# A change to a kernel

A Trainium2 kernel in Tile. Each change is traced through the code before it is run; then its result is given, and at the end why.

## The inputs

From the reference program:

~~~python
kernel_name = 'mk_decoder_preln_d1_seqx_r4_683c66'
~~~

The reference program's inputs, by name, type and shape:

~~~text
x: float32 [32, 128, 256]
ctx_1024: float32 [32, 128, 256]
L0_attn_Wq: float32 [256, 256]
L0_attn_bq: float32 [256]
L0_attn_Wk: float32 [256, 256]
L0_attn_bk: float32 [256]
L0_attn_Wv: float32 [256, 256]
L0_attn_bv: float32 [256]
L0_attn_Wo: float32 [256, 256]
L0_attn_bo: float32 [256]
L0_xattn_Wq: float32 [256, 256]
L0_xattn_Wk: float32 [256, 256]
L0_xattn_Wv: float32 [256, 256]
L0_ffn_w1_w: float32 [1024, 256]
L0_ffn_w1_s: float32 [1024]
L0_ffn_w2_w: float32 [1024, 256]
L0_ffn_w2_s: float32 [1024]
L0_ffn_h1_w: float32 [1024, 1024]
L0_ffn_h1_s: float32 [1024]
L0_ffn_h2_w: float32 [1024, 1024]
L0_ffn_h2_s: float32 [1024]
L0_ffn_w3_w: float32 [256, 1024]
L0_ffn_w3_s: float32 [256]
~~~

## The kernel

This version passes the check below.

~~~python
from contextlib import ExitStack
import concourse.bass as bass
import concourse.tile as tile
from concourse import mybir
from concourse.bass import ts
from concourse.masks import make_identity, make_upper_triangular
from concourse._compat import with_exitstack
F32 = mybir.dt.float32
I32 = mybir.dt.int32
F32R = mybir.dt.float32r
AF = mybir.ActivationFunctionType
ALU = mybir.AluOpType
AX = mybir.AxisListType
PSUM = bass.MemoryType.PSUM
P = 128
B, S, D = 32, 128, 256
H, HD = 16, 16
HID = 1024
DC = D // P
HC = HID // P
NB = 4
TB = NB * S
NBLK = B // NB
NPAIR = B // 2
SKEW = 3
G = 4
VW = 2 * HD
LN_EPS = 1e-5
ATTN_EPS = 1e-6
A_TAGS = {"xna", "xTa", "e", "r", "ka", "qa2", "at0", "at1", "fa", "oa", "oT"}
ORDERED = {getattr(mybir.EngineType, n) for n in ("PE", "Activation", "DVE", "Pool")}
NEWTON = 3
RSQRT_SEED = 1597463007.0
FFN_SLICES = (
    [(m, k, HID) for m in (0, 1) for k in range(DC)]
    + [(m, k, HID) for m in (2, 3) for k in range(HC)]
    + [(4, k, D) for k in range(HC)]
)
QK_SCALE = 0.25
@with_exitstack
def decoder_block_kernel(
    ctx: ExitStack,
    tc: tile.TileContext,
    x: bass.AP,
    ctxT: bass.AP,
    wattn: bass.AP,
    w1T: bass.AP,
    w2T: bass.AP,
    h1T: bass.AP,
    h2T: bass.AP,
    w3T: bass.AP,
    cols: bass.AP,
    rows: bass.AP,
    out: bass.AP,
):
    nc = tc.nc
    const = ctx.enter_context(tc.tile_pool(name="const", bufs=1))
    xpool = ctx.enter_context(tc.tile_pool(name="xpool", bufs=1))
    tiny = ctx.enter_context(tc.tile_pool(name="tiny", bufs=1))
    small = ctx.enter_context(tc.tile_pool(name="small", bufs=4))
    col = const.tile([P, cols.shape[1]], F32, name="col")
    flags = const.tile([P, 2 * len(FFN_SLICES)], F32, name="flags")
    ident = const.tile([P, P], F32, name="ident")
    make_identity(nc, ident)
    causal = const.tile([P, P], F32, name="causal")
    make_upper_triangular(nc, causal, val=1.0, diag=True)
    warm = tiny.tile([P, 1], F32, name="warm")
    nc.vector.memset(warm, 0.0)
    nc.scalar.activation(warm, warm, AF.Exp)
    nc.scalar.dma_start(out=col, in_=cols)
    C_PAR, C_PARS, C_BQ, C_BK, C_W1, C_W2, C_H1, C_H2 = 0, 2, 4, 6, 8, 16, 24, 32
    row = const.tile([P, 3, D], F32, name="row")
    xs = [xpool.tile([P, 2, D], F32, tag=f"x{n}", name=f"x{n}") for n in range(NPAIR)]
    def batch(b):
        return xs[b // 2][:, b % 2, :]
    W1, W2, H1 = (
        const.tile([P, w.shape[0] // P, w.shape[1]], F32R, name=n) for n, w in (("W1", w1T), ("W2", w2T), ("H1", h1T))
    )
    nc.gpsimd.memset(flags, 0.0)
    nmean3 = tiny.tile([P, B], F32, name="nmean3")
    rstd3 = tiny.tile([P, B], F32, name="rstd3")
    def load(n, dst):
        which, k, width = FFN_SLICES[n]
        nc.gpsimd.dma_start(out=dst[:, k, :], in_=(w1T, w2T, h1T, h2T, w3T)[which][ts(k, P), :])
    def again(raws, n):
        which, k, width = FFN_SLICES[n]
        pieces = []
        for h in range(0, width, TB):
            cols = slice(h, min(h + TB, width))
            raw = raws()[:, : cols.stop - h]
            nc.sync.dma_start(out=raw, in_=(w1T, w2T, h1T, h2T, w3T)[which][ts(k, P), cols])
            pieces.append((raw, cols))
        return n, pieces
    def test(dst, n, pieces):
        for raw, cols in pieces:
            flag = 2 * n + cols.start // TB
            nc.vector.scalar_tensor_tensor(
                raw, raw, 1.0, dst[:, FFN_SLICES[n][1], cols].bitcast(F32), ALU.mult, ALU.not_equal,
                accum_out=flags[:, flag : flag + 1],
            )
    def pair_stats(n, nmean, rstd):
        mv = small.tile([P, 2, 2], F32, tag="mv", name="mv")
        for j in range(2):
            st = small.tile([P, 6], F32, tag="st", name="st")
            nc.vector.bn_stats(out=st, in_=xs[n][:, j, :])
            nc.vector.bn_aggr(out=mv[:, j, :], in_=st)
        nc.vector.tensor_scalar(nmean, mv[:, :, 0], -1.0, None, ALU.mult)
        v = small.tile([P, 2], F32, tag="v", name="v")
        nc.vector.tensor_scalar(v, mv[:, :, 1], LN_EPS, None, ALU.add)
        nc.vector.tensor_scalar(rstd.bitcast(I32), v.bitcast(I32), -0.5, RSQRT_SEED, ALU.mult, ALU.add)
        hv = small.tile([P, 2], F32, tag="hv", name="hv")
        nc.vector.tensor_scalar(hv, v, -0.5, None, ALU.mult)
        t = small.tile([P, 2], F32, tag="t", name="t")
        for _ in range(NEWTON):
            nc.gpsimd.tensor_tensor(t, rstd, rstd, ALU.mult)
            nc.gpsimd.tensor_tensor(t, t, hv, ALU.mult)
            nc.gpsimd.tensor_scalar(t, t, 1.5, None, ALU.add)
            nc.gpsimd.tensor_tensor(rstd, rstd, t, ALU.mult)
    X_TAGS = [f"r{i}" for i in range(4)]
    S_TAGS = [f"r{i}" for i in range(4, 20)]
    G_TAGS = X_TAGS + ["r20"] + [f"l{i}" for i in range(11)]
    hid, psum = {}, {}
    def ffn_bank(name):
        return psum["pool"].tile([P, TB], F32, tag=psum["tag"], name=name)
    def temporary(tag, name, bufs, width=TB):
        return hid["r"].tile([P, width], F32, tag=tag, name=name, bufs=bufs)
    def split(t, name, tags, engine=nc.gpsimd):
        high, low = (
            hid[tag[0]].tile([P, TB], F32R, tag=tag, name=f"{name}{part}", bufs=1)
            for tag, part in zip(tags, "hl")
        )
        (engine.copy if engine is nc.scalar else engine.tensor_copy)(high, t)
        nc.vector.tensor_tensor(low, t, high.bitcast(F32), ALU.subtract)
        return high, low
    def ffn_input(blk, res):
        xns = []
        for j in range(NB):
            b = blk * NB + j
            xn = temporary("xn", "xn", 4, D)
            nc.vector.tensor_scalar(
                xn, batch(b), nmean3[:, b : b + 1], rstd3[:, b : b + 1], ALU.add, ALU.mult
            )
            xns.append(xn)
        pts = []
        for c in range(DC):
            pt = ffn_bank("pt")
            for j in range(NB):
                nc.tensor.transpose(pt[:, ts(j, S)], xns[j][:, ts(c, P)], ident)
            pts.append(pt)
        yield
        for c in range(DC):
            res.append(split(pts[c], "x", X_TAGS[2 * c : 2 * c + 2], nc.scalar))
    def hidden(w, src, c):
        pp = ffn_bank("ph")
        for k, parts in enumerate(src):
            for part in range(2):
                nc.tensor.matmul(
                    pp,
                    lhsT=w[:, k, ts(c, P)],
                    rhs=parts[part],
                    start=(k == 0 and part == 0),
                    stop=(k == len(src) - 1 and part == 1),
                )
        return pp
    def ffn_gate(src, c, res):
        one, two = hidden(W1, src, c), hidden(W2, src, c)
        yield
        sil = temporary("sil", "sil", 2)
        nc.scalar.activation(sil, one, AF.Silu, scale=col[:, C_W1 + c : C_W1 + c + 1])
        t = temporary("h", "hs", 3)
        nc.vector.scalar_tensor_tensor(t, two, col[:, C_W2 + c : C_W2 + c + 1], sil, ALU.mult, ALU.mult)
        res.append(split(t, "s", S_TAGS[2 * c : 2 * c + 2]))
    def ffn_gelu(w, src, c, c_scale, tags, res):
        pp = hidden(w, src, c)
        yield
        t = temporary("h", "hg", 3)
        nc.scalar.activation(t, pp, AF.Gelu, scale=col[:, c_scale + c : c_scale + c + 1])
        res.append(split(t, "g", tags[2 * c : 2 * c + 2]))
    def whole(parts):
        for _ in parts:
            pass
    late = [n for n, (which, _, _) in enumerate(FFN_SLICES) if which > 2]
    edge = ctx.enter_context(tc.tile_pool(name="edge", bufs=1, side="right"))
    edge.tile([P, 120], F32, name="edge")
    right, left, ffn = ctx.enter_context(ExitStack()), ExitStack(), ctx.enter_context(ExitStack())
    with left, tc.manual_schedule(engines=ORDERED):
        def pool(stack, name, bufs, **kw):
            return stack.enter_context(tc.tile_pool(name=name, bufs=bufs, **kw))
        wb, att_b = pool(left, "wb", 1, side="left"), pool(left, "att_b", 2, side="left")
        wa, att_a = pool(right, "wa", 1, side="right"), pool(right, "att_a", 2, side="right")
        stages = pool(right, "stages", 2, side="right")
        ps_s = pool(left, "ps_s", 1, space=PSUM)
        ps_m = pool(left, "ps_m", 4, space=PSUM)
        psum.update(pool=ps_m, tag="m")
        def buffer(shape, dtype, tag, name, **kw):
            side = att_a if tag in A_TAGS else att_b
            return side.tile(shape, dtype, tag=tag, name=name, **kw)
        WA = wa.tile([P, 4, DC, D], F32, name="WA")
        WB = wb.tile([P, 3, DC, D], F32, name="WB")
        loads = iter(range(NPAIR))
        def load_x(count):
            for _, n in zip(range(count), loads):
                nc.sync.dma_start(out=xs[n], in_=x[2 * n : 2 * n + 2].rearrange("b s d -> s b d"))
        def load_w(queue, n):
            queue.dma_start(
                out=WA[:, n] if n < 4 else WB[:, n - 4], in_=wattn[n].rearrange("(c p) o -> p c o", p=P)
            )
        cT0 = buffer([P, DC, 2 * S], F32, tag="cT", name="cT")
        load_x(1)
        load_w(nc.scalar, 6)
        nc.sync.dma_start(out=cT0, in_=ctxT[:, : 2 * S].rearrange("(c p) t -> p c t", p=P))
        load_w(nc.scalar, 5)
        load_w(nc.sync, 0)
        load_w(nc.scalar, 1)
        load_x(1)
        load_w(nc.sync, 2)
        nc.sync.dma_start(out=row, in_=rows.partition_broadcast(P))
        load_w(nc.sync, 3)
        load_x(2)
        load_w(nc.sync, 4)
        load_x(NPAIR)
        WQ, WK, WV, WO = (WA[:, n] for n in range(4))
        XQ, XK, XV = (WB[:, n] for n in range(3))
        va, vb = (
            [side.tile([P, 2, H, VW], F32, name=f"{name}{n}") for n in range(2)]
            for side, name in ((wa, "va"), (wb, "vb"))
        )
        zs = [wb.tile([P, G, 32], F32, name=f"z{n}") for n in range(2)]
        sel = tiny.tile([P, 4], F32, name="sel")
        ones = wb.tile([P, P], F32R, name="ones")
        def fill(v):
            nc.gpsimd.memset(v[:, :, :, HD:], 1.0)
        def constants():
            for z in zs:
                nc.gpsimd.memset(z, 0.0)
            nc.vector.tensor_reduce(
                sel, ident.rearrange("p (g u i) -> p i g u", g=G, i=4)[:, :, :, 0:2], AX.XY, ALU.add
            )
            nc.vector.tensor_scalar(ones, ident, 0.0, 1.0, ALU.mult, ALU.add)
        def bank(name):
            return ps_m.tile([P, 4, S], F32, tag="m", name=name)
        def scores_banks(name):
            return [ps_s.tile([P, 2, 4, S], F32, tag=f"s{u}", name=f"{name}{u}") for u in range(2)]
        def normed_pair(n, nmean, rstd, tag):
            xns = []
            for j in range(2):
                xn = buffer([P, D], F32, tag=tag, name=tag, bufs=4)
                nc.gpsimd.tensor_scalar(
                    xn, xs[n][:, j, :], nmean[:, j : j + 1], rstd[:, j : j + 1], ALU.add, ALU.mult
                )
                xns.append(xn)
            return xns
        def transposed_pair(xns, tag):
            pt = bank("pt").rearrange("p a s -> p (a s)").rearrange("p (c j s) -> p c j s", c=DC, j=2)
            for j in range(2):
                for c in range(DC):
                    nc.tensor.transpose(pt[:, c, j, :], xns[j][:, ts(c, P)], ident)
            xT = buffer([P, DC, 2 * S], F32, tag=tag, name=tag, bufs=1)
            nc.scalar.copy(xT.rearrange("p c t -> p (c t)"), pt.rearrange("p c j s -> p (c j s)"))
            return xT
        def project(w, src):
            pp = bank("pp").rearrange("p a s -> p (a s)").rearrange("p (c t) -> p c t", c=DC)
            for c in range(DC):
                for d in range(DC):
                    nc.tensor.matmul(
                        pp[:, c, :], lhsT=w[:, d, ts(c, P)], rhs=src[:, d, :], start=(d == 0), stop=(d == DC - 1)
                    )
            return pp
        def token_major(pp, w, src):
            for d in range(DC):
                nc.tensor.matmul(pp, lhsT=src[:, d, :], rhs=w[:, d, :], start=(d == 0), stop=(d == DC - 1))
            return pp
        def values(w, src):
            pp = bank("pv").rearrange("p a s -> p (a s)").rearrange("p (j o) -> p j o", j=2)
            for j in range(2):
                token_major(pp[:, j, :], w, src[:, :, ts(j, S)])
            return pp.rearrange("p j (h e) -> p j h e", e=HD)
        def masked(src, c0, tag):
            two = buffer([P, DC, 2, 2 * S], F32, tag=tag, name=tag)
            for par in range(2):
                nc.gpsimd.tensor_scalar(
                    two[:, :, par, :], src, col[:, c0 + par : c0 + par + 1], 0.0, ALU.mult, ALU.add
                )
            return two
        def scores(sc, loaded, streamed, j, c, start, stop):
            for g in range(G):
                nc.tensor.matmul(
                    sc[g // 2][:, g % 2, 2 * c : 2 * c + 2, :],
                    lhsT=loaded[32 * g : 32 * g + 32, c, ts(j, S)],
                    rhs=streamed[32 * g : 32 * g + 32, c, :, ts(j, S)],
                    start=start,
                    stop=stop,
                )
        def weighted(weights, v, tag):
            pf = bank("pf")
            for i in range(4):
                for g in range(G):
                    nc.tensor.matmul(
                        pf[32 * g : 32 * g + 32, i, :],
                        lhsT=v[:, 4 * i + g, :],
                        rhs=weights[g // 2][:, g % 2, i, :],
                        start=True,
                        stop=True,
                    )
            f = buffer([P, 4, S], F32, tag=tag, name=tag)
            nc.scalar.copy(f, pf)
            return f
        def divided(f, add, tag):
            po = bank("po")
            for i in range(4):
                nc.tensor.transpose(po[:, i, :], f[:, i, :], ident)
            po = po.rearrange("p i (g w) -> p (i g) w", w=VW)
            rden = small.tile([P, H], F32, tag="rden", name="rden", bufs=2)
            if add:
                nc.vector.tensor_scalar(rden, po[:, :, HD], add, None, ALU.add)
                nc.vector.reciprocal(rden, rden)
            else:
                nc.vector.reciprocal(rden, po[:, :, HD])
            o = buffer([P, D], F32, tag=tag, name=tag)
            nc.vector.tensor_tensor(
                o.rearrange("p (h e) -> p h e", e=HD),
                po[:, :, 0:HD],
                rden.unsqueeze(2).to_broadcast([P, H, HD]),
                ALU.mult,
            )
            return o
        def pair_scalars():
            return (
                small.tile([P, 2], F32, tag="nmean", name="nmean"),
                small.tile([P, 2], F32, tag="rstd", name="rstd"),
            )
        A = [dict() for _ in range(NPAIR)]
        def a_norm(m):
            scal = pair_scalars()
            pair_stats(m, *scal)
            A[m]["xn"] = normed_pair(m, *scal, "xna")
        def a_bias(m):
            for j in range(2):
                nc.gpsimd.tensor_tensor(xs[m][:, j, :], xs[m][:, j, :], row[:, 1, :], ALU.add)
        def a_transpose(m):
            A[m]["xT"] = transposed_pair(A[m].pop("xn"), "xTa")
        def phi(pp, c0, tag=None):
            e = buffer([P, DC, 2 * S], F32, tag="e", name="e", bufs=1)
            r = buffer([P, DC, 2 * S], F32, tag="r", name="r", bufs=1)
            for c in range(DC):
                nc.scalar.activation(e[:, c, :], pp[:, c, :], AF.Exp, bias=col[:, c0 + c : c0 + c + 1])
            for c in range(DC):
                nc.scalar.activation(r[:, c, :], pp[:, c, :], AF.Relu, bias=col[:, c0 + c : c0 + c + 1])
            t = buffer([P, DC, 2 * S], F32, tag=tag, name=tag) if tag else e
            nc.vector.scalar_tensor_tensor(t, e, 1.0, r, ALU.min, ALU.add)
            return t
        def a_keys(m):
            A[m]["k"] = phi(project(WK, A[m]["xT"]), C_BK, "ka")
        def a_queries(m):
            A[m]["q"] = masked(phi(project(WQ, A[m]["xT"]), C_BQ), C_PAR, "qa2")
        def a_values(m):
            A[m]["v"] = v = va[m % 2]
            nc.vector.tensor_tensor(
                v[:, :, :, 0:HD],
                values(WV, A[m].pop("xT")),
                row[:, 0, :].rearrange("p (h e) -> p h e", e=HD).unsqueeze(1).to_broadcast([P, 2, H, HD]),
                ALU.add,
            )
        def a_scores(m, j):
            sc = scores_banks("sa")
            for c in range(DC):
                scores(sc, A[m]["k"], A[m]["q"], j, c, True, True)
            A[m]["w", j] = weights = []
            for u in range(2):
                at = buffer([P, 2, 4, S], F32, tag=f"at{u}", name="at", bufs=1)
                nc.vector.tensor_tensor(
                    at.rearrange("p g i s -> p (g i) s"),
                    sc[u].rearrange("p g i s -> p (g i) s"),
                    causal.unsqueeze(1).to_broadcast([P, 8, S]),
                    ALU.mult,
                )
                weights.append(at)
        def a_weighted(m, j):
            A[m]["f", j] = weighted(A[m].pop(("w", j)), A[m]["v"][:, j], "fa")
        def a_divide(m, j):
            A[m]["o", j] = divided(A[m].pop(("f", j)), ATTN_EPS, "oa")
        def a_turn(m, j):
            pt = bank("pot").rearrange("p a s -> p (a s)")[:, : DC * S]
            o = A[m].pop(("o", j))
            for c in range(DC):
                nc.tensor.transpose(pt[:, ts(c, P)], o[:, ts(c, P)], ident)
            oT = buffer([P, DC, S], F32, tag="oT", name="oT")
            nc.scalar.copy(oT.rearrange("p c s -> p (c s)"), pt)
            A[m]["oT", j] = oT
        def a_out(m, j):
            pp = token_major(bank("pw").rearrange("p a s -> p (a s)")[:, :D], WO, A[m].pop(("oT", j)))
            nc.vector.tensor_tensor(xs[m][:, j, :], pp, xs[m][:, j, :], ALU.add)
            if j == 1:
                scal = pair_scalars()
                pair_stats(m, *scal)
                Bs[m]["xn"] = normed_pair(m, *scal, "xnb")
        Bs = [dict() for _ in range(NPAIR)]
        def b_load(m):
            cT = buffer([P, DC, 2 * S], F32, tag="cT", name="cT")
            nc.sync.dma_start(out=cT, in_=ctxT[:, ts(m, 2 * S)].rearrange("(c p) t -> p c t", p=P))
            Bs[m]["c"] = cT
        def b_transpose(m):
            Bs[m]["xT"] = transposed_pair(Bs[m].pop("xn"), "xTb")
        def b_queries(m):
            pp = project(XQ, Bs[m].pop("xT"))
            Bs[m]["q"] = q = buffer([P, DC, 2 * S], F32, tag="qb", name="qb")
            nc.scalar.copy(q, pp)
            Bs[m]["q2"] = masked(q, C_PARS, "qb2")
        def b_keys(m):
            pp = project(XK, Bs[m].pop("c"))
            Bs[m]["k"] = k = buffer([P, DC, 2 * S], F32, tag="kb", name="kb")
            nc.scalar.copy(k, pp)
            Bs[m]["k2"] = k2 = buffer([P, DC, 2, 2 * S], F32, tag="kb2", name="kb2", bufs=1)
            for par in range(2):
                nc.scalar.activation(
                    k2[:, :, par, :], pp, AF.Copy, scale=col[:, C_PARS + par : C_PARS + par + 1]
                )
        def b_values(m):
            Bs[m]["v"] = v = vb[m % 2]
            nc.scalar.copy(v[:, :, :, 0:HD], values(XV, Bs[m]["c"]))
        def b_maxima(m, j):
            sc = scores_banks("sm")
            for c in range(DC):
                scores(sc, Bs[m]["q"], Bs[m]["k2"], j, c, True, True)
            z = zs[j]
            nm = small.tile([P, G, 4], F32, tag="nm", name="nm", bufs=2)
            for u in range(2):
                nc.vector.tensor_reduce(
                    nm[:, 2 * u : 2 * u + 2, :], sc[u], AX.X, ALU.max, negate=True
                )
            high = z[:, :, 0:4].bitcast(F32R)
            nc.vector.tensor_copy(high, nm)
            nc.vector.tensor_tensor(z[:, :, 4:8], nm, z[:, :, 0:4], ALU.subtract)
        def b_turn_maxima(m, j):
            pz = bank("pz").rearrange("p a s -> p (a s)")[:, :S]
            nc.tensor.transpose(pz, zs[j].rearrange("p g r -> p (g r)"), ident)
            mT = buffer([P, 4, S], F32R, tag="mT", name="mT")
            nc.vector.tensor_tensor(
                mT, pz.unsqueeze(1).to_broadcast([P, 4, S]), sel.unsqueeze(2).to_broadcast([P, 4, S]), ALU.mult
            )
            Bs[m]["mT", j] = mT
        def b_scores(m, j):
            sc = scores_banks("se")
            for c in range(DC):
                scores(sc, Bs[m]["k"], Bs[m]["q2"], j, c, c == 0, False)
            mT = Bs[m].pop(("mT", j))
            for g in range(G):
                nc.tensor.matmul(
                    sc[g // 2][:, g % 2],
                    lhsT=ones[32 * g : 32 * g + 32, :],
                    rhs=mT[32 * g : 32 * g + 32],
                    start=False,
                    stop=True,
                )
            Bs[m]["w", j] = weights = []
            for u in range(2):
                pr = buffer([P, 2, 4, S], F32, tag=f"pr{u}", name="pr", bufs=1)
                nc.scalar.activation(pr, sc[u], AF.Exp)
                weights.append(pr)
        def b_weighted(m, j):
            Bs[m]["f", j] = weighted(Bs[m].pop(("w", j)), Bs[m]["v"][:, j], "fb")
        def b_divide(m, j):
            o = divided(Bs[m].pop(("f", j)), None, "ob")
            nc.gpsimd.tensor_tensor(xs[m][:, j, :], xs[m][:, j, :], o, ALU.add)
            if j == 1:
                pair_stats(m, nmean3[:, 2 * m : 2 * m + 2], rstd3[:, 2 * m : 2 * m + 2])
        both = [
            (b_maxima, 0, 0), (b_weighted, -1, 1), (a_divide, -1, 1), (b_transpose, 1), (b_values, 1),
            (a_scores, 0, 0), (b_turn_maxima, 0, 0), (b_divide, -1, 1), (a_turn, -1, 1), (a_transpose, 1),
            (b_queries, 1), (b_scores, 0, 0), (a_weighted, 0, 0), (a_out, -1, 1), (a_keys, 1),
            (b_maxima, 0, 1), (b_weighted, 0, 0), (a_divide, 0, 0), (a_bias, 1), (a_queries, 1),
            (a_scores, 0, 1), (b_turn_maxima, 0, 1), (b_divide, 0, 0), (a_turn, 0, 0), (b_keys, 1),
            (b_scores, 0, 1), (a_weighted, 0, 1), (a_out, 0, 0), (a_norm, 2), (a_values, 1), (b_load, 2),
        ]
        first = [
            (a_norm, 2), (a_scores, 0, 0), (a_turn, -1, 1), (a_queries, 1), (a_out, -1, 1),
            (a_weighted, 0, 0), (a_scores, 0, 1), (a_divide, 0, 0), (a_keys, 1), (a_values, 1),
            (a_weighted, 0, 1), (a_turn, 0, 0), (a_bias, 2), (a_transpose, 2), (a_out, 0, 0), (a_divide, 0, 1),
            (b_transpose, 1), (b_queries, 1), (b_load, 2),
        ]
        prologue = SKEW
        def beside():
            if fills:
                begun.append(fills.pop(0)())
                next(begun[-1])
        def settle():
            while begun:
                whole(begun.pop(0))
        alone = [
            (b_load, 2), (b_maxima, 0, 0), settle, (b_weighted, -1, 1), (a_divide, -1, 1), (b_transpose, 1),
            (b_values, 1), (b_turn_maxima, 0, 0), (b_divide, -1, 1), (a_turn, -1, 1),
            (b_queries, 1), (b_scores, 0, 0), (a_out, -1, 1), beside,
            (b_maxima, 0, 1), settle, (b_weighted, 0, 0), beside,
            (b_turn_maxima, 0, 1), (b_divide, 0, 0), settle, (b_keys, 1), (b_scores, 0, 1), beside,
        ]
        last = [
            (b_maxima, 0, 0), settle, (b_weighted, -1, 1), beside, (b_turn_maxima, 0, 0), (b_divide, -1, 1),
            settle, (b_scores, 0, 0), beside, (b_maxima, 0, 1), settle, (b_weighted, 0, 0), beside,
            (b_turn_maxima, 0, 1), (b_divide, 0, 0), settle, (b_scores, 0, 1), beside,
        ]
        rest = [(b_weighted, -1, 1), settle, beside, (b_divide, -1, 1), settle]
        def step(m):
            b = m - SKEW
            units = (
                first if m < prologue else both if m < NPAIR
                else alone if b < NPAIR - 1 else last if b < NPAIR else rest
            )
            for unit in units:
                if unit in (beside, settle):
                    if (a_out, NPAIR - 1, 1) in done:
                        unit()
                    continue
                f, ahead, *j = unit
                n = ahead + (b if f.__name__.startswith("b_") else m)
                if 0 <= n < NPAIR and (f, n, *j) not in done:
                    done.add((f, n, *j))
                    f(n, *j)
                    if (f, n, *j) == (a_out, NPAIR - 1, 1):
                        right.close()
                        hid["r"] = pool(ffn, "hr", 1, side="right", reuse_waits="tile")
        block, begun = {"x": [], "s": [], "g": []}, []
        fills = [lambda: ffn_input(0, block["x"])]
        fills += [lambda c=c: ffn_gate(block["x"], c, block["s"]) for c in range(HC)]
        fills += [lambda c=c: ffn_gelu(H1, block["s"], c, C_H1, G_TAGS, block["g"]) for c in range(2)]
        done = {(a_norm, 0), (a_norm, 1), (a_bias, 0), (a_bias, 1), (a_transpose, 1)}
        done |= {(b_load, 0), (b_keys, 0), (b_values, 0)}
        Bs[0]["c"] = cT0
        a_norm(0)
        b_values(0)
        b_keys(0)
        a_transpose(0)
        a_queries(0)
        a_norm(1)
        a_keys(0)
        fill(va[0])
        a_values(0)
        a_transpose(1)
        a_bias(0)
        a_bias(1)
        for v in (va[1], vb[0], vb[1]):
            fill(v)
        constants()
        spare = [n for n, (which, _, _) in enumerate(FFN_SLICES) if which <= 2]
        for m in range(NPAIR + SKEW + 1):
            waiting = None
            if m >= prologue and spare:
                n = spare.pop(0)
                dst = (W1, W2, H1)[FFN_SLICES[n][0]]
                load(n, dst)
                waiting = again(lambda: stages.tile([P, TB], F32, tag="stage", name="stage"), n)
            step(m)
            if waiting:
                test(dst, *waiting)
    with ffn:
        wf = pool(ffn, "wf", 1, side="left", reuse_waits="tile")
        H2 = wf.tile([P, HC, HID], F32R, name="H2")
        W3 = wf.tile([P, HC, D], F32R, name="W3")
        for n in late:
            load(n, (H2, W3)[FFN_SLICES[n][0] - 3])
        hid["l"] = pool(ffn, "hl", 1, side="left", reuse_waits="tile")
        psum.update(pool=pool(ffn, "ps_f", 8, space=PSUM, reuse_waits="tile"), tag="mm")
        late = iter(late)
        for blk in range(NBLK):
            if blk:
                for _, n in zip(range(4), late):
                    test((H2, W3)[FFN_SLICES[n][0] - 3], *again(lambda: temporary("sil", "raw", 2), n))
                block = {"x": [], "s": [], "g": []}
                whole(ffn_input(blk, block["x"]))
            for c in range(len(block["s"]), HC):
                whole(ffn_gate(block["x"], c, block["s"]))
            for c in range(len(block["g"]), HC):
                whole(ffn_gelu(H1, block["s"], c, C_H1, G_TAGS, block["g"]))
            h = []
            for c in range(HC):
                whole(ffn_gelu(H2, block["g"], c, C_H2, S_TAGS, h))
            if blk == NBLK - 1:
                nc.vector.tensor_reduce(warm, flags, AX.X, ALU.add)
                one = tiny.tile([P, 1], F32, name="one")
                nc.gpsimd.memset(one, 1.0)
                pc = ffn_bank("pc")
                nc.tensor.matmul(pc[0:1, 0:1], lhsT=warm, rhs=one, start=True, stop=True)
                inexact = tiny.tile([1, 1], mybir.dt.int32, name="inexact")
                nc.vector.tensor_scalar(inexact, pc[0:1, 0:1], 0.0, None, ALU.is_gt)
            for j in range(NB):
                b = blk * NB + j
                py = ffn_bank("py")
                for k in range(HC):
                    for part in range(2):
                        nc.tensor.matmul(
                            py[:, :D],
                            lhsT=h[k][part][:, ts(j, S)],
                            rhs=W3[:, k, :],
                            start=(k == 0 and part == 0),
                            stop=(k == HC - 1 and part == 1),
                        )
                y = temporary("y", "y", 2, D)
                nc.vector.tensor_tensor(y, py[:, :D], row[:, 2, :], ALU.mult)
                nc.gpsimd.tensor_tensor(y, y, batch(b), ALU.add)
                nc.sync.dma_start(out=out[b], in_=y)
    n_inexact = nc.values_load(
        inexact[0:1, 0:1], min_val=0, max_val=1, skip_runtime_bounds_check_because="it is 0 or 1"
    )
    with tc.If(n_inexact > 0):
        with tc.tile_pool(name="wg", bufs=1) as wg, tc.tile_pool(name="hig", bufs=2) as hig, tc.tile_pool(
            name="ps_g", bufs=8, space=PSUM
        ) as ps_g:
            full = []
            for w in (w1T, w2T, h1T, h2T, w3T):
                t = wg.tile([P, w.shape[0] // P, w.shape[1]], F32, name=f"G{len(full)}")
                nc.sync.dma_start(out=t, in_=w.rearrange("(c p) o -> p c o", p=P))
                full.append(t)
            def product(w, src, c):
                pp = ps_g.tile([P, TB], F32, tag="mm", name="pg")
                for k, t in enumerate(src):
                    nc.tensor.matmul(
                        pp[:, :S], lhsT=w[:, k, ts(c, P)], rhs=t, start=(k == 0), stop=(k == len(src) - 1)
                    )
                return pp[:, :S]
            def layer(make):
                res = []
                for c in range(HC):
                    t = hig.tile([P, S], F32, tag="gh", name="gh", bufs=20)
                    make(t, c)
                    res.append(t)
                return res
            for b in range(B):
                xn = hig.tile([P, D], F32, tag="xn", name="gxn")
                nc.vector.tensor_scalar(
                    xn, batch(b), nmean3[:, b : b + 1], rstd3[:, b : b + 1], ALU.add, ALU.mult
                )
                h = []
                for c in range(DC):
                    pt = ps_g.tile([P, TB], F32, tag="mm", name="gpt")
                    nc.tensor.transpose(pt[:, :S], xn[:, ts(c, P)], ident)
                    t = hig.tile([P, S], F32, tag="xT", name="gxT", bufs=4)
                    nc.scalar.copy(t, pt[:, :S])
                    h.append(t)
                def gated(t, c):
                    sil = hig.tile([P, S], F32, tag="gs", name="gs")
                    nc.scalar.activation(
                        sil, product(full[0], h, c), AF.Silu, scale=col[:, C_W1 + c : C_W1 + c + 1]
                    )
                    nc.vector.scalar_tensor_tensor(
                        t, product(full[1], h, c), col[:, C_W2 + c : C_W2 + c + 1], sil, ALU.mult, ALU.mult
                    )
                h = layer(gated)
                for w, c_scale in ((full[2], C_H1), (full[3], C_H2)):
                    h = layer(
                        lambda t, c: nc.scalar.activation(
                            t, product(w, h, c), AF.Gelu, scale=col[:, c_scale + c : c_scale + c + 1]
                        )
                    )
                py = ps_g.tile([P, TB], F32, tag="mm", name="pgy")
                for k in range(HC):
                    nc.tensor.matmul(
                        py[:, :D], lhsT=h[k], rhs=full[4][:, k, :], start=(k == 0), stop=(k == HC - 1)
                    )
                y = hig.tile([P, D], F32, tag="gy", name="gy")
                nc.vector.tensor_tensor(y, py[:, :D], row[:, 2, :], ALU.mult)
                nc.gpsimd.tensor_tensor(y, y, batch(b), ALU.add)
                nc.sync.dma_start(out=out[b], in_=y)
def kernel(**inputs):
    import numpy as np
    import concourse.bacc as bacc
    from concourse.bass_utils import run_bass_kernel_spmd as run
    a = {k: np.asarray(v) for k, v in inputs.items()}
    def columns(v):
        return v.reshape(-1, P).T
    odd = (np.arange(P) // HD) % 2
    parity = np.stack([1 - odd, odd], axis=1).astype(np.float32)
    scaled_parity = np.where(parity > 0, np.float32(QK_SCALE), np.float32(0))
    by_group = np.arange(D).reshape(DC, 2, G, HD).transpose(0, 2, 1, 3).reshape(D)
    arrays = {
        "x": a["x"],
        "ctxT": a["ctx_1024"].reshape(B * S, D).T,
        "wattn": np.stack(
            [
                (a[n][by_group] if n[-2:] in ("Wq", "Wk") else a[n]).T
                for n in (
                    "L0_attn_Wq", "L0_attn_Wk", "L0_attn_Wv", "L0_attn_Wo",
                    "L0_xattn_Wq", "L0_xattn_Wk", "L0_xattn_Wv",
                )
            ]
        ),
        "w1T": a["L0_ffn_w1_w"].T,
        "w2T": a["L0_ffn_w2_w"].T,
        "h1T": a["L0_ffn_h1_w"].T,
        "h2T": a["L0_ffn_h2_w"].T,
        "w3T": a["L0_ffn_w3_w"].T,
        "cols": np.concatenate(
            [parity, scaled_parity]
            + [
                columns(a[n][by_group] if n[-2:] in ("bq", "bk") else a[n])
                for n in (
                    "L0_attn_bq", "L0_attn_bk",
                    "L0_ffn_w1_s", "L0_ffn_w2_s", "L0_ffn_h1_s", "L0_ffn_h2_s",
                )
            ],
            axis=1,
        ),
        "rows": np.stack([a["L0_attn_bv"], a["L0_attn_bo"], a["L0_ffn_w3_s"]]),
    }
    nc = bacc.Bacc("TRN2", target_bir_lowering=False, num_devices=1)
    ins, args = {}, []
    for name, v in arrays.items():
        v = np.ascontiguousarray(v)
        ins[f"in_{name}_dram"] = v
        args.append(
            nc.dram_tensor(f"in_{name}_dram", v.shape, mybir.dt.from_np(v.dtype), kind="ExternalInput").ap()
        )
    args.append(nc.dram_tensor("out_0_dram", (B, S, D), F32, kind="ExternalOutput").ap())
    with tile.TileContext(nc) as tc:
        decoder_block_kernel(tc, *args)
    r = run(nc, [ins], core_ids=[0])
    return r.results[0]["out_0_dram"]
~~~

## The check

Each version is built for the chip and then run in the instruction-level simulator with its race detector on. The run must end, and the outputs must be finite and agree with the reference within bounds. A version can fail by a data race, a semaphore race, a deadlock, NaN or inf, wrong values, a read of memory that it has not written, or a refusal by the build. The simulator fills memory that was never written with NaN and refuses most reads of bytes that still belong to an earlier tile. Tile gives a tile its slot at its first write; tiles of one tag take their slots in the order in which the code first writes them, while other ready work may be reordered; a deadlock over slots is found when the kernel is built.

## Change 1, to the kernel above

~~~diff
--- before.py
+++ after.py
@@ -64,9 +64,12 @@
     make_identity(nc, ident)
     causal = const.tile([P, P], F32, name="causal")
     make_upper_triangular(nc, causal, val=1.0, diag=True)
-    warm = tiny.tile([P, 1], F32, name="warm")
-    nc.vector.memset(warm, 0.0)
-    nc.scalar.activation(warm, warm, AF.Exp)
+    warms = tiny.tile([P, 2], F32, name="warms")
+    zero, warm = warms[:, 0:1], warms[:, 1:2]
+    nc.vector.memset(zero, 0.0)
+    def load_exp():
+        nc.scalar.activation(warm, zero, AF.Exp)
+    load_exp()
     nc.scalar.dma_start(out=col, in_=cols)
     C_PAR, C_PARS, C_BQ, C_BK, C_W1, C_W2, C_H1, C_H2 = 0, 2, 4, 6, 8, 16, 24, 32
     row = const.tile([P, 3, D], F32, name="row")
@@ -98,7 +101,7 @@
                 raw, raw, 1.0, dst[:, FFN_SLICES[n][1], cols].bitcast(F32), ALU.mult, ALU.not_equal,
                 accum_out=flags[:, flag : flag + 1],
             )
-    def pair_stats(n, nmean, rstd):
+    def pair_stats(n, nmean, rstd, engine=nc.gpsimd):
         mv = small.tile([P, 2, 2], F32, tag="mv", name="mv")
         for j in range(2):
             st = small.tile([P, 6], F32, tag="st", name="st")
@@ -112,10 +115,10 @@
         nc.vector.tensor_scalar(hv, v, -0.5, None, ALU.mult)
         t = small.tile([P, 2], F32, tag="t", name="t")
         for _ in range(NEWTON):
-            nc.gpsimd.tensor_tensor(t, rstd, rstd, ALU.mult)
-            nc.gpsimd.tensor_tensor(t, t, hv, ALU.mult)
-            nc.gpsimd.tensor_scalar(t, t, 1.5, None, ALU.add)
-            nc.gpsimd.tensor_tensor(rstd, rstd, t, ALU.mult)
+            engine.tensor_tensor(t, rstd, rstd, ALU.mult)
+            engine.tensor_tensor(t, t, hv, ALU.mult)
+            engine.tensor_scalar(t, t, 1.5, None, ALU.add)
+            engine.tensor_tensor(rstd, rstd, t, ALU.mult)
     X_TAGS = [f"r{i}" for i in range(4)]
     S_TAGS = [f"r{i}" for i in range(4, 20)]
     G_TAGS = X_TAGS + ["r20"] + [f"l{i}" for i in range(11)]
@@ -124,71 +127,80 @@
         return psum["pool"].tile([P, TB], F32, tag=psum["tag"], name=name)
     def temporary(tag, name, bufs, width=TB):
         return hid["r"].tile([P, width], F32, tag=tag, name=name, bufs=bufs)
-    def split(t, name, tags, engine=nc.gpsimd):
-        high, low = (
-            hid[tag[0]].tile([P, TB], F32R, tag=tag, name=f"{name}{part}", bufs=1)
-            for tag, part in zip(tags, "hl")
-        )
-        (engine.copy if engine is nc.scalar else engine.tensor_copy)(high, t)
-        nc.vector.tensor_tensor(low, t, high.bitcast(F32), ALU.subtract)
+    def part(name, tag):
+        return hid[tag[0]].tile([P, TB], F32R, tag=tag, name=name, bufs=1)
+    lows = []
+    def split(t, name, tags, high_engine=nc.gpsimd, low_engine=nc.vector):
+        high, low = part(f"{name}h", tags[0]), part(f"{name}l", tags[1])
+        (high_engine.copy if high_engine is nc.scalar else high_engine.tensor_copy)(high, t)
+        lows.append(lambda: low_engine.tensor_tensor(low, t, high.bitcast(F32), ALU.subtract))
         return high, low
-    def ffn_input(blk, res):
+    def finish():
+        while lows:
+            lows.pop(0)()
+    def ffn_norm(blk, engine=nc.vector):
         xns = []
-        for j in range(NB):
-            b = blk * NB + j
-            xn = temporary("xn", "xn", 4, D)
-            nc.vector.tensor_scalar(
-                xn, batch(b), nmean3[:, b : b + 1], rstd3[:, b : b + 1], ALU.add, ALU.mult
-            )
+        for n in range(2 * blk, 2 * blk + 2):
+            xn = stages.tile([P, 2, D], F32, tag="stage", name="xn")
+            for j in range(2):
+                b = 2 * n + j
+                engine.tensor_scalar(
+                    xn[:, j, :], batch(b), nmean3[:, b : b + 1], rstd3[:, b : b + 1], ALU.add, ALU.mult
+                )
             xns.append(xn)
+        return xns
+    def ffn_input(xns, res):
         pts = []
         for c in range(DC):
             pt = ffn_bank("pt")
             for j in range(NB):
-                nc.tensor.transpose(pt[:, ts(j, S)], xns[j][:, ts(c, P)], ident)
+                nc.tensor.transpose(pt[:, ts(j, S)], xns[j // 2][:, j % 2, ts(c, P)], ident)
             pts.append(pt)
         yield
         for c in range(DC):
             res.append(split(pts[c], "x", X_TAGS[2 * c : 2 * c + 2], nc.scalar))
+        finish()
     def hidden(w, src, c):
         pp = ffn_bank("ph")
         for k, parts in enumerate(src):
-            for part in range(2):
+            for p in range(2):
                 nc.tensor.matmul(
                     pp,
                     lhsT=w[:, k, ts(c, P)],
-                    rhs=parts[part],
-                    start=(k == 0 and part == 0),
-                    stop=(k == len(src) - 1 and part == 1),
+                    rhs=parts[p],
+                    start=(k == 0 and p == 0),
+                    stop=(k == len(src) - 1 and p == 1),
                 )
         return pp
-    def ffn_gate(src, c, res):
+    def ffn_gate(src, c, res, low_engine=nc.vector):
         one, two = hidden(W1, src, c), hidden(W2, src, c)
         yield
         sil = temporary("sil", "sil", 2)
         nc.scalar.activation(sil, one, AF.Silu, scale=col[:, C_W1 + c : C_W1 + c + 1])
         t = temporary("h", "hs", 3)
         nc.vector.scalar_tensor_tensor(t, two, col[:, C_W2 + c : C_W2 + c + 1], sil, ALU.mult, ALU.mult)
-        res.append(split(t, "s", S_TAGS[2 * c : 2 * c + 2]))
-    def ffn_gelu(w, src, c, c_scale, tags, res):
+        finish()
+        res.append(split(t, "s", S_TAGS[2 * c : 2 * c + 2], low_engine=low_engine))
+    def ffn_gelu(w, src, c, c_scale, tags, res, low_engine=nc.vector):
         pp = hidden(w, src, c)
         yield
         t = temporary("h", "hg", 3)
         nc.scalar.activation(t, pp, AF.Gelu, scale=col[:, c_scale + c : c_scale + c + 1])
-        res.append(split(t, "g", tags[2 * c : 2 * c + 2]))
+        res.append(split(t, "g", tags[2 * c : 2 * c + 2], low_engine=low_engine))
+        finish()
     def whole(parts):
         for _ in parts:
             pass
     late = [n for n, (which, _, _) in enumerate(FFN_SLICES) if which > 2]
     edge = ctx.enter_context(tc.tile_pool(name="edge", bufs=1, side="right"))
     edge.tile([P, 120], F32, name="edge")
-    right, left, ffn = ctx.enter_context(ExitStack()), ExitStack(), ctx.enter_context(ExitStack())
-    with left, tc.manual_schedule(engines=ORDERED):
-        def pool(stack, name, bufs, **kw):
-            return stack.enter_context(tc.tile_pool(name=name, bufs=bufs, **kw))
+    ffn, right, left = (ctx.enter_context(ExitStack()) for _ in range(3))
+    def pool(stack, name, bufs, **kw):
+        return stack.enter_context(tc.tile_pool(name=name, bufs=bufs, **kw))
+    stages = pool(ffn, "stages", 2, side="right")
+    with tc.manual_schedule(engines=ORDERED):
         wb, att_b = pool(left, "wb", 1, side="left"), pool(left, "att_b", 2, side="left")
         wa, att_a = pool(right, "wa", 1, side="right"), pool(right, "att_a", 2, side="right")
-        stages = pool(right, "stages", 2, side="right")
         ps_s = pool(left, "ps_s", 1, space=PSUM)
         ps_m = pool(left, "ps_m", 4, space=PSUM)
         psum.update(pool=ps_m, tag="m")
@@ -207,9 +219,9 @@
             )
         cT0 = buffer([P, DC, 2 * S], F32, tag="cT", name="cT")
         load_x(1)
+        load_w(nc.scalar, 5)
+        nc.sync.dma_start(out=cT0, in_=ctxT[:, : 2 * S].rearrange("(c p) t -> p c t", p=P))
         load_w(nc.scalar, 6)
-        nc.sync.dma_start(out=cT0, in_=ctxT[:, : 2 * S].rearrange("(c p) t -> p c t", p=P))
-        load_w(nc.scalar, 5)
         load_w(nc.sync, 0)
         load_w(nc.scalar, 1)
         load_x(1)
@@ -332,7 +344,7 @@
         A = [dict() for _ in range(NPAIR)]
         def a_norm(m):
             scal = pair_scalars()
-            pair_stats(m, *scal)
+            pair_stats(m, *scal, engine=nc.gpsimd if m else nc.vector)
             A[m]["xn"] = normed_pair(m, *scal, "xna")
         def a_bias(m):
             for j in range(2):
@@ -407,7 +419,7 @@
             nc.scalar.copy(q, pp)
             Bs[m]["q2"] = masked(q, C_PARS, "qb2")
         def b_keys(m):
-            pp = project(XK, Bs[m].pop("c"))
+            pp = project(XK, Bs[m]["c"])
             Bs[m]["k"] = k = buffer([P, DC, 2 * S], F32, tag="kb", name="kb")
             nc.scalar.copy(k, pp)
             Bs[m]["k2"] = k2 = buffer([P, DC, 2, 2 * S], F32, tag="kb2", name="kb2", bufs=1)
@@ -484,8 +496,12 @@
                 begun.append(fills.pop(0)())
                 next(begun[-1])
         def settle():
-            while begun:
-                whole(begun.pop(0))
+            for parts in begun:
+                whole(parts)
+            finish()
+            if block["s"] and begun:
+                load_exp()
+            begun.clear()
         alone = [
             (b_load, 2), (b_maxima, 0, 0), settle, (b_weighted, -1, 1), (a_divide, -1, 1), (b_transpose, 1),
             (b_values, 1), (b_turn_maxima, 0, 0), (b_divide, -1, 1), (a_turn, -1, 1),
@@ -515,22 +531,24 @@
                 if 0 <= n < NPAIR and (f, n, *j) not in done:
                     done.add((f, n, *j))
                     f(n, *j)
+                    if (f, n, *j) == (a_norm, NPAIR - 1):
+                        block["xn"] = ffn_norm(0, nc.gpsimd)
                     if (f, n, *j) == (a_out, NPAIR - 1, 1):
                         right.close()
                         hid["r"] = pool(ffn, "hr", 1, side="right", reuse_waits="tile")
         block, begun = {"x": [], "s": [], "g": []}, []
-        fills = [lambda: ffn_input(0, block["x"])]
-        fills += [lambda c=c: ffn_gate(block["x"], c, block["s"]) for c in range(HC)]
-        fills += [lambda c=c: ffn_gelu(H1, block["s"], c, C_H1, G_TAGS, block["g"]) for c in range(2)]
+        fills = [lambda: ffn_input(block["xn"], block["x"])]
+        fills += [lambda c=c: ffn_gate(block["x"], c, block["s"], nc.gpsimd) for c in range(HC)]
+        fills += [lambda c=c: ffn_gelu(H1, block["s"], c, C_H1, G_TAGS, block["g"], nc.gpsimd) for c in range(2)]
         done = {(a_norm, 0), (a_norm, 1), (a_bias, 0), (a_bias, 1), (a_transpose, 1)}
         done |= {(b_load, 0), (b_keys, 0), (b_values, 0)}
         Bs[0]["c"] = cT0
         a_norm(0)
+        b_keys(0)
         b_values(0)
-        b_keys(0)
         a_transpose(0)
+        a_norm(1)
         a_queries(0)
-        a_norm(1)
         a_keys(0)
         fill(va[0])
         a_values(0)
@@ -551,29 +569,66 @@
             step(m)
             if waiting:
                 test(dst, *waiting)
-    with ffn:
+        left.close()
         wf = pool(ffn, "wf", 1, side="left", reuse_waits="tile")
         H2 = wf.tile([P, HC, HID], F32R, name="H2")
         W3 = wf.tile([P, HC, D], F32R, name="W3")
-        for n in late:
-            load(n, (H2, W3)[FFN_SLICES[n][0] - 3])
         hid["l"] = pool(ffn, "hl", 1, side="left", reuse_waits="tile")
         psum.update(pool=pool(ffn, "ps_f", 8, space=PSUM, reuse_waits="tile"), tag="mm")
-        late = iter(late)
+        def last_weights(n):
+            return (H2, W3)[FFN_SLICES[n][0] - 3]
+        loading, testing = iter(late), iter(late)
+        def load_some():
+            for _, n in zip(range(3), loading):
+                load(n, last_weights(n))
+        def raw():
+            return temporary("sil", "raw", 2)
+        def layer(blk, w, src, c_scale, tags, res):
+            waiting = None
+            for c in range(len(res), HC):
+                load_some()
+                parts = ffn_gelu(w, src, c, c_scale, tags, res)
+                if blk and c % 4 == 0:
+                    n = next(testing, None)
+                    waiting = None if n is None else (last_weights(n), *again(raw, n))
+                whole(parts)
+                if waiting and c % 4 == 3:
+                    test(*waiting)
+        def project_out(py, h, j, chunks):
+            for k in chunks:
+                for p in range(2):
+                    nc.tensor.matmul(
+                        py[:, :D],
+                        lhsT=h[k][p][:, ts(j, S)],
+                        rhs=W3[:, k, :],
+                        start=(k == 0 and p == 0),
+                        stop=(k == HC - 1 and p == 1),
+                    )
+        def put_out(py, b):
+            y = temporary("y", "y", 2, D)
+            nc.vector.tensor_tensor(y, py[:, :D], row[:, 2, :], ALU.mult)
+            (nc.vector if b == B - 1 else nc.gpsimd).tensor_tensor(y, y, batch(b), ALU.add)
+            nc.sync.dma_start(out=out[b], in_=y)
         for blk in range(NBLK):
-            if blk:
-                for _, n in zip(range(4), late):
-                    test((H2, W3)[FFN_SLICES[n][0] - 3], *again(lambda: temporary("sil", "raw", 2), n))
-                block = {"x": [], "s": [], "g": []}
-                whole(ffn_input(blk, block["x"]))
             for c in range(len(block["s"]), HC):
                 whole(ffn_gate(block["x"], c, block["s"]))
-            for c in range(len(block["g"]), HC):
-                whole(ffn_gelu(H1, block["s"], c, C_H1, G_TAGS, block["g"]))
-            h = []
-            for c in range(HC):
-                whole(ffn_gelu(H2, block["g"], c, C_H2, S_TAGS, h))
-            if blk == NBLK - 1:
+            finish()
+            layer(blk, H1, block["s"], C_H1, G_TAGS, block["g"])
+            h, xns, begun = [], None, []
+            if blk < NBLK - 1:
+                xns = ffn_norm(blk + 1)
+            layer(blk, H2, block["g"], C_H2, S_TAGS, h)
+            block = {"x": [], "s": [], "g": []}
+            pys = [ffn_bank("py") for _ in range(2)]
+            for j in range(2):
+                project_out(pys[j], h, j, range(HC - 1))
+            for j in range(2):
+                project_out(pys[j], h, j, [HC - 1])
+                put_out(pys[j], blk * NB + j)
+            if xns:
+                begun = ffn_input(xns, block["x"])
+                next(begun)
+            else:
                 nc.vector.tensor_reduce(warm, flags, AX.X, ALU.add)
                 one = tiny.tile([P, 1], F32, name="one")
                 nc.gpsimd.memset(one, 1.0)
@@ -581,22 +636,13 @@
                 nc.tensor.matmul(pc[0:1, 0:1], lhsT=warm, rhs=one, start=True, stop=True)
                 inexact = tiny.tile([1, 1], mybir.dt.int32, name="inexact")
                 nc.vector.tensor_scalar(inexact, pc[0:1, 0:1], 0.0, None, ALU.is_gt)
-            for j in range(NB):
-                b = blk * NB + j
+            for j in range(2, NB):
                 py = ffn_bank("py")
-                for k in range(HC):
-                    for part in range(2):
-                        nc.tensor.matmul(
-                            py[:, :D],
-                            lhsT=h[k][part][:, ts(j, S)],
-                            rhs=W3[:, k, :],
-                            start=(k == 0 and part == 0),
-                            stop=(k == HC - 1 and part == 1),
-                        )
-                y = temporary("y", "y", 2, D)
-                nc.vector.tensor_tensor(y, py[:, :D], row[:, 2, :], ALU.mult)
-                nc.gpsimd.tensor_tensor(y, y, batch(b), ALU.add)
-                nc.sync.dma_start(out=out[b], in_=y)
+                project_out(py, h, j, range(HC))
+                whole(begun)
+                put_out(py, blk * NB + j)
+    for stack in (left, right, ffn):
+        stack.close()
     n_inexact = nc.values_load(
         inexact[0:1, 0:1], min_val=0, max_val=1, skip_runtime_bounds_check_because="it is 0 or 1"
     )
~~~

### Trace

1. Hunks in order.
- `warm` becomes `warms` [P,2] in `tiny`, split into `zero` and `warm`, with `load_exp()`.
- `pair_stats` takes an engine for the Newton steps.
- `split` now queues its low subtraction in `lows`, and `finish()` drains it.
- `ffn_norm` is new. It writes two [P,2,D] tiles of tag "stage". `ffn_input` receives them.
- `hidden` renames its loop variable. The gate and gelu units take a `low_engine`.
- `stages` (bufs 2, right side) moves to stack `ffn`, below `wa`.
- The DMAs of slices 5 and 6 swap. `a_norm(0)` runs its Newton steps on Vector. `b_keys` no longer pops "c".
- `settle` reloads Exp. After `a_norm(NPAIR-1)`, `ffn_norm(0, nc.gpsimd)` is called. The start order changes.
- The second phase moves inside `manual_schedule`, with `load_some`, `layer`, `project_out`, `put_out` and explicit closes.

2. Does `warm` have a writer before each read? `zero` is memset first, the activation reads it and writes `warm`, and the final reduce overwrites `warm` before the matmul reads it. Each element has its writer.

3. Is Vector legal for the Newton steps? All operands are [P,2] F32 in SBUF, and both engines take `tensor_tensor` and `tensor_scalar`. Legal.

4. Is every low part written before it is read? `ffn_gate` calls `finish()` before its own `split`, so the low of chunk c waits for the next gate's `finish()`, for `settle`, or for the `finish()` after the gate loop. `settle` runs `whole` on everything begun and then `finish()`, and `beside` issues the next consumer matmuls only later. In the second phase, `finish()` stands between the gates and `layer(blk, H1, ...)`. `ffn_gelu` and `ffn_input` finish themselves. The deferred `t` has tag "h" with bufs 3, and one low is pending at most, so its slot can be released. With `nc.gpsimd` as low engine, `t`, `high` and `low` are all SBUF tiles. The x split reads PSUM `pts`, but through Scalar and the default Vector, which respects the rule that GpSimd has no PSUM access.

5. Does `Bs[m]["c"]` survive for both users? `b_values` and `b_keys` only index it now, so the new initial order of keys then values finds it. The cT tag has two slots. `b_load(2)` in the steady list comes after both users of the older tile.

6. What shares the tag "stage", and when? The pool has two slots. `stages.tile([P, TB], ...)` is 512 F32, and `stages.tile([P, 2, D], ...)` is also 512 F32, so the sizes match. The order of first writes has to be walked.

7. Spare count: `FFN_SLICES` with which <= 2 gives 2 + 2 + 8 = 12. The condition `m >= prologue and spare` with prologue 3 pops one slice per step, at m = 3, 4, ..., 14. Each width is HID = 1024, and `range(0, width, TB)` with TB = 512 gives two pieces. Every such step therefore takes two stage tiles, written by `nc.sync.dma_start` ahead of `step(m)` and read by `test` after `step(m)`.

8. When is `ffn_norm(0, nc.gpsimd)` called? `(a_norm, 2)` runs with n = m + 2. In `first`, m = 0, 1, 2 give pairs 2, 3, 4. In `both`, m = 3 gives 5, m = 8 gives 10, and m = 13 gives 15 = NPAIR - 1. The call falls in step 13. Its inputs `nmean3` and `rstd3` for batches 0 to 3 come from `b_divide` of pairs 0 and 1, run by m = 5, so the values exist.

9. Step 13 in slots: `again` takes raw13a and raw13b in both slots. Inside the step, Pool reaches the write of xn0 and must have raw13a released by `test` on Vector. After `a_norm` the step holds only `a_values(14)` and `b_load(12)`. `a_values` needs PE and `xTa`, made from earlier Pool work, and nothing from Pool behind the blocked write. Vector therefore passes it, runs `test`, and frees both slots. Pool then writes xn0 and xn1. Step 13 does not close a cycle.

10. Step 14: slice 11 is still in `spare`, so `again` asks for raw14a and raw14b. Both slots now belong to xn0 and xn1. What releases them? Their only readers are the transposes in `ffn_input`: `nc.tensor.transpose(pt[...], xns[j // 2][:, j % 2, ts(c, P)], ident)`.

11. When are those transposes issued? `ffn_input` is the first entry of `fills`, started by `beside`, and `beside` acts only `if (a_out, NPAIR - 1, 1) in done`. `(a_out, -1, 1)` gives n = 15 at m = 16. No `beside` is in `both`, so steps 14 and 15 issue none. The first possible one is in step 16, after `a_out(15, 1)`.

12. Does Vector get there without raw14? Vector is in `ORDERED`, so its stream keeps program order. `test(dst, *waiting)` of step 14 reads raw14a and raw14b and stands before every Vector instruction of steps 15 and 16. The chain is:
- `test` of step 14 waits for the raw14 DMAs;
- those DMAs wait for the slots of xn0 and xn1;
- the slots wait for the PE transposes of step 16;
- PE, also ordered, must first run step 15, for example `a_weighted(15, 0)`, which reads `at` tiles written by Vector's causal multiplication in `a_scores(15, 0)`;
- that multiplication stands behind `test` of step 14 on Vector.
The cycle is closed.

13. Could another order avoid it? Tiles of one tag are first written in code order: raw13a, raw13b, xn0, xn1, raw14a, raw14b. The raw14 DMAs are on the sync queue, outside `ORDERED`, but hoisting them does not help, since they may not precede xn0 and xn1 in the tag. A third slot does not exist: `pool(ffn, "stages", 2, side="right")`, and neither tile call gives bufs. In the old code `xn` had its own tag with bufs 4 in the hr pool, so raw14 had only raw13 before it.

14. The remaining places, briefly. `stages` lies below `wa` on the right, so `right.close()` leaves it, and hr opens above it; the left side closes before wf opens. `sil` has two slots: `layer` takes two raws at c = 0 and c = 4 and tests them at c = 3 and c = 7, with no other sil tile in between. With 16 late slices and two per layer in blocks from 1 on, the tests finish in time. `load_some` issues three slices per gelu unit; layer H1 of block 0 has six units, enough for all 16 before layer H2. `project_out` keeps start only on k = 0, p = 0, each in its own bank.

15. Weighing: the slot cycle of steps 10 to 13 holds on every schedule, and it is found when the kernel is built, before any value is computed. No other place produced a fault. The forecast is a deadlock over the two "stage" slots, with the slice 11 comparison in step 14 and the early normalised tiles waiting on each other.

Verdict before the run: it deadlocks (chance of passing: 4 in 100).

### Result

The version deadlocked.

~~~text
DeadlockException: Deadlock detected!
Tile stage_5374 (needed by I-5375, InstDMACopy from kernel.py::94) is waiting for a slot of tag 'stage' (without tag= or offset=, a tile's tag is its name) of pool 'stages' (bufs=2); all of that tag's slots are held by xn_5357, xn_5360.
Tile cT_6081 (needed by I-6082, InstDMACopy from kernel.py::412) is waiting for a slot of tag 'cT' (without tag= or offset=, a tile's tag is its name) of pool 'att_b' (bufs=2); all of that tag's slots are held by cT_5748, cT_6079.
Tile sa0_5809 (needed by I-5811, InstMatmult from kernel.py::299) is waiting for a slot of tag 's0' of pool 'ps_s' (bufs=1); all of that tag's slots are held by sm0_5752.
If the tiles on a line above must be live at the same time, raise bufs= for their tag or give some of them another tag.
  line 758, in kernel: with tile.TileContext(nc) as tc:
~~~

## Trying a fix

Steps 10 to 13 found this cycle. stage_5374 is step 14's first comparison buffer; xn_5357 and xn_5360 hold both slots; sm0_5752 and the cT lines are stalls behind it. The early `ffn_norm` must follow slice 11's buffers, so its call moves into step 15.

~~~diff
--- before.py
+++ after.py
@@ -532,5 +532,5 @@
                     done.add((f, n, *j))
                     f(n, *j)
-                    if (f, n, *j) == (a_norm, NPAIR - 1):
+                    if (f, n, *j) == (a_scores, NPAIR - 1, 0):
                         block["xn"] = ffn_norm(0, nc.gpsimd)
                     if (f, n, *j) == (a_out, NPAIR - 1, 1):
~~~

Unit `(a_scores, 15, 0)` runs once, in step 15, when `spare` is empty. The normalised tiles then wait only for step 14's `test`, already ahead on Vector, and nothing else asks for the tag before the step 16 transposes. No byte is added. The remaining risk is a fault in the rewritten second phase, such as its tile lifetimes or pool closing, which the deadlock could have hidden. Chance of passing: 86 in 100.

The patched version passed the check.

The pass confirms that placing the first writes after slice 11's buffers breaks the cycle; the patched version was not run on a chip. The patch cures the fault and gives up a part of the early start: block 0's normalisation moves from step 13 to step 15. "must follow slice 11's buffers" is too strong: a tag of its own with two slots would also break the cycle, but only if room were first made for its 4,096 bytes a partition, which the first phase's pools do not leave.

## Why change 1 failed

The check's text gives the rule: tiles of one tag are first written in code order, so once both slots are held, a later tile waits until an earlier holder's last reader has run. Before the change, `xn` had its own tag with `bufs` 4 in the `hr` pool, which opens only after `(a_out, NPAIR - 1, 1)`, so no comparison buffer could wait for a normalised tile.

On a chip. The build stops while the instructions are being ordered, so no program exists and nothing reaches a chip.

The trace in hindsight. Steps 7, 8 and 10 to 13 decided it. The message confirms the holders and the waiting DMA. Its scores line shows PE stopping at `a_scores(15, 0)`, before the `a_weighted(15, 0)` that step 12 gave as its example.

Step 14 is false in "takes two raws at c = 0 and c = 4": that holds for the eight H2 slices, while a W3 slice has width 256 and gives one. Its safe conclusion stands.

The patched version keeps the lines weighed in steps 2 to 5 and 14, and its pass shows no fault there under the check.

To carry over. When a long-lived tile moves onto a tag used by short-lived staging tiles, list that tag's first writes in code order. Where a later one needs the long-lived tile's slot, check that nothing which that tile's last reader depends on waits for the later one, as happens here through an engine with fixed order that must consume the later one first. A later first write in front of that reader is harmless when a slot is free for it, or when neither that reader nor anything it depends on, an engine's fixed order included, waits for that write.
